# A change to a kernel

A Trainium2 kernel in raw Bass. Each change is traced through the code before it is run; then its result is given, and at the end why.

## The inputs

The reference program's inputs, by name, type and shape:

~~~text
L0_attn_x: float32 [4, 512, 128]
L0_attn_W_in: float32 [128, 512]
L0_attn_conv_w: float32 [256, 1, 4]
L0_attn_conv_b: float32 [256]
L0_attn_W_x: float32 [256, 40]
L0_attn_W_dt: float32 [8, 256]
L0_attn_b_dt: float32 [256]
L0_attn_A_log: float32 [256, 16]
L0_attn_D: float32 [256]
L0_attn_W_out: float32 [256, 128]
L0_ffn_gate_w: float32 [128, 32]
L0_ffn_gate_bias: float32 [32]
L0_ffn_shared_gate_w: float32 [128, 256]
L0_ffn_shared_down_w: float32 [128, 128]
L0_ffn_expert_gate_w: float32 [32, 128, 128]
L0_ffn_expert_down_w: float32 [32, 64, 128]
L1_attn_wq: float32 [128, 128]
L1_attn_wk: float32 [128, 128]
L1_attn_wv: float32 [128, 128]
L1_attn_wo: float32 [128, 128]
L1_attn_Aq: float32 [128, 8]
L1_attn_Bq: float32 [8, 128]
L1_attn_Av: float32 [128, 8]
L1_attn_Bv: float32 [8, 128]
L1_ffn_w_gate: int32 [384, 128]
L1_ffn_w_up: int32 [384, 128]
L1_ffn_w_down: int32 [128, 384]
~~~

## The kernel

This version passes the check below. Parts that the changes do not touch are left out, as marked.

~~~python
from contextlib import ExitStack
import numpy as np
import concourse.bass as bass
from concourse import mybir
F32 = mybir.dt.float32
BF16 = mybir.dt.bfloat16
I32 = mybir.dt.int32
U32 = mybir.dt.uint32
ALU = mybir.AluOpType
ACT = mybir.ActivationFunctionType
AX_X = mybir.AxisListType.X
P = 128
BATCH, SEQ = 4, 512
TILES = BATCH * SEQ // P
TPB = SEQ // P
HALVES = 2
STATES = 16
TAPS = 4
PAD = TAPS - 1
DT_RANK = 8
BC = 2 * STATES
PARTS = 3
EXPERTS, TOPK, EH = 32, 4, 64
PAIRS = EXPERTS // 2
SHARED = PAIRS
EPS = 1e-5
# ... lines 27 to 32 stand in the diff
HIDDEN, HID_CHUNKS = 384, 3
LORA_R, LORA_SCALE = 8, 32.0 / 8.0
QUANT = 1.0 / 127.0
N_STORES = 6
QUADS = 4
PERIODS = 16
W_SLOTS, REP_SLOTS = 4, 3
SCALE = float(DH) ** -0.5
# ... lines 41 to 47 stand in the diff
    COMB = 4
    stats = sb("stats", [P, TILES, 6])
    mean_var = sb("mean_var", [P, TILES, 2])
    std = sb("std", [P, TILES])
# ... lines 52 to 69 left out
    conv_b = sb("conv_b", [P, HALVES])
    LOW = BC
    W_x = sb("W_x", [P, HALVES, LOW + DT_RANK])
    W_dt = sb("W_dt", [LOW + DT_RANK, HALVES * P])
    b_dt = sb("b_dt", [P, HALVES])
    skip = sb("skip", [P, HALVES])
# ... lines 76 to 83 left out
    xtm, xnP, A = T["xtm"], T["xnP"], T["A"]
    u, sres, low = T["u"], T["sres"], T["low"]
    x_in = [sem(f"x_in{g}") for g in range(BATCH)]
    ident_in, small_in, win_in, proj_in = sem("ident_in"), sem("small_in"), sem("win_in"), sem("proj_in")
    eps_set, pads_set, a_ready, a_neg, tap_ready = (sem(n) for n in ("eps_set", "pads_set", "a_ready", "a_neg", "tap_ready"))
    stat_done, aggr_done, std_done, rstd_done, xn_ready, turned, xnT_ready = (sem(n) for n in (
        "stat_done", "aggr_done", "std_done", "rstd_done", "xn_ready", "turned", "xnT_ready"))
    logits_ready, scores_ready, top_done, route, comb_done, comb_turned, comb_ready = (sem(n) for n in (
        "logits_ready", "scores_ready", "top_done", "route", "comb_done", "comb_turned", "comb_ready"))
    xi_ready, res_ready, u_ready, sres_ready, low_kept, low_ready, z_ready = (sem(n) for n in (
        "xi_ready", "res_ready", "u_ready", "sres_ready", "low_kept", "low_ready", "z_ready"))
    conv_step, conv_ready, conv0_ready, u0_ready = (sem(n) for n in ("conv_step", "conv_ready", "conv0_ready",
                                                                     "u0_ready"))
    abs_done, expz_done, softlog_ready, zpos_done, delta_ready, skip_ready = (
        sem(n) for n in ("abs_done", "expz_done", "softlog_ready", "zpos_done", "delta_ready", "skip_ready"))
    du_ready = sem("du_ready")
# ... lines 100 to 108 left out
    def _(sp):
# ... lines 110 to 112 left out
        sp.dma_start(T["ident"][:], D["ident"]).then_inc(ident_in, 16)
        load_x(1)
        sp.dma_start(W_in[:], D["W_in"]).then_inc(win_in, 16)
        sp.dma_start(taps[:], D["taps"]).then_inc(win_in, 16)
        load_x(2)
        load_x(3)
        for dst, name in proj:
            sp.dma_start(dst, D[name]).then_inc(proj_in, 16)
        for dst, src in T["expert_loads"]:
            sp.dma_start(dst, src).then_inc(T["experts_in"], 16)
# ... lines 123 to 130 left out
        for dst, src in T["w1_loads"]:
            sp.dma_start(dst, src).then_inc(T["w1_in"], 16)
# ... lines 133 to 159 left out
    def _(pool):
        nc.gpsimd.memset(eps[:], EPS).then_inc(eps_set, 1)
        nc.gpsimd.memset(xnP[:, :, 0:PAD], 0.0).then_inc(pads_set, 1)
        for dst, name in small:
            pool.dma_start(dst[:], D[name]).then_inc(small_in, 16)
        pool.wait_ge(proj_in, 16 * n_proj)
        pool.wait_ge(ident_in, 16)
        for k in range(HALVES):
            nc.gpsimd.tensor_tensor(T["skip_diag"][:, k, :], T["ident"][:], skip[:, k:k + 1].to_broadcast([P, P]),
                                    ALU.mult).then_inc(skip_ready, 1)
        pool.wait_ge(skip_ready, HALVES)
    @block.scalar
    def _(act):
# ... lines 173 to 178 left out
        def keep_xnT(b):
            act.wait_ge(turned, b + 1)
            nc.scalar.copy(xnP[:, b, PAD:], bank[:, TURN + b, :]).then_inc(xnT_ready, 1)
        def gates(b):
# ... lines 183 to 185 left out
            nc.scalar.activation(sres[:, b], bank[:, RES:RES + 2, :], ACT.Silu).then_inc(sres_ready, 1)
# ... lines 187 to 237 left out
    def _(dve):
# ... lines 239 to 245 left out
        def normalise(b):
# ... lines 247 to 250 left out
            for n in range(b * TPB, (b + 1) * TPB):
                last = nc.vector.tensor_scalar(xn[:, n, :], xtm[:, n, :], mean_var[:, n, 0:1], rstd[:, n:n + 1],
                                               ALU.subtract, ALU.mult)
            last.then_inc(xn_ready, 1)
# ... lines 255 to 264 left out
        def convolve(b):
# ... lines 266 to 269 left out
            nc.vector.tensor_scalar(conv[:], xi, tap_columns[:, TAPS - 1:TAPS], None, ALU.mult).then_inc(conv_step, 1)
# ... lines 271 to 312 left out
        nc.vector.tensor_tensor(scores[:], scores[:], hit[:, 0], ALU.mult).then_inc(route, 1)
# ... lines 314 to 319 left out
        nc.vector.tensor_tensor(comb[:].rearrange("p n b e -> p b n e"), by_batch(scores[:]),
                                by_batch(winv[:].unsqueeze(2).to_broadcast([P, TILES, EXPERTS])),
                                ALU.mult).then_inc(comb_done, 1)
        for b in range(3, BATCH):
            convolve(b)
        def finish(b):
# ... lines 326 to 329 left out
            nc.vector.tensor_tensor(du[b], delta[b], u[:, b], ALU.mult).then_inc(du_ready, 1)
# ... lines 331 to 336 left out
        nc.vector.tensor_scalar(A[:], A[:], -1.0, None, ALU.mult).then_inc(a_neg, 1)
# ... lines 338 to 342 left out
    def _(pe):
        def turn(b):
            pe.wait_ge(xn_ready, b + 1)
            for n in range(TPB):
                last = nc.tensor.transpose(bank[:, TURN + b, n * P:(n + 1) * P], xn[:, b * TPB + n, :], T["ident"][:])
            last.then_inc(turned, 1)
        def in_proj(b, first):
# ... lines 350 to 355 left out
            for tap in range(TAPS):
                mm = nc.tensor.matmul(bank[:, XI, :], W_tap[:, tap, :], xnP[:, b, tap:tap + SEQ],
                                      start=(tap == 0), stop=(tap == TAPS - 1))
            mm.then_inc(conv0_ready, 1)
            if not first:
                pe.wait_ge(sres_ready, b)
            for k in range(HALVES):
                mm = nc.tensor.matmul(bank[:, RES + k, :], W_in[:, (2 + k) * P:(3 + k) * P], xnP[:, b, PAD:],
                                      start=True, stop=True)
            mm.then_inc(res_ready, 1)
        def b_and_c(b, first):
# ... lines 367 to 369 left out
            for k in range(HALVES):
                mm = nc.tensor.matmul(bank[0:LOW + DT_RANK, BCB, :], W_x[:, k, :], u[:, b, k, :],
                                      start=(k == 0), stop=(k == 1))
            mm.then_inc(low_ready, 1)
        def z(b):
# ... lines 375 to 377 left out
            for k in range(HALVES):
                mm = nc.tensor.matmul(bank[:, Z + k, :], W_dt[LOW:, k * P:(k + 1) * P], low[LOW:, b, :],
                                      start=True, stop=True)
            mm.then_inc(z_ready, 1)
# ... lines 382 to 392 left out
        for n in range(TILES):
            cols = slice(PAD + (n % TPB) * P, PAD + (n % TPB + 1) * P)
            last = nc.tensor.matmul(logits[:, n * EXPERTS:(n + 1) * EXPERTS], xnP[:, n // TPB, cols], gate_w[:],
                                    start=True, stop=True)
        last.then_inc(logits_ready, 1)
# ... lines 398 to 406 left out
        for n in range(TPB):
            last = nc.tensor.transpose(bank[:, COMB, n * P:(n + 1) * P], comb[:, n, :, :].rearrange("p b e -> p (b e)"), T["ident"][:])
        last.then_inc(comb_turned, 1)
# ... lines 410 to 412 left out
def load_c(sp, T, b, q):
    src = T["c_dram"][b, 4 * q:4 * q + 4, :].unsqueeze(0).to_broadcast([32, 4, SEQ])
    sp.dma_start(T["c_rep"][:, q, :], src).then_inc(T["c_in"][q], 16)
def load_weights(sp, T, n):
    e = n // PERIODS * EXPERTS + n % PERIODS * 2
    src = T["comb_dram"][e:e + 2, :].unsqueeze(0).to_broadcast([EH, 2, SEQ])
    sp.dma_start(T["w_rep"][:, n % W_SLOTS, :], src).then_inc(T["w_in"][n % W_SLOTS], 16)
def rep_of(n):
    return n // 8 * 2 + n % 2
def load_rows(sp, T, r, name):
    b, half, gp, slot = r // 4, r // 2 % 2, r % 2, r % REP_SLOTS
    for g in range(2):
        rows = T[name + "_dram"][b, half, 64 * gp + 32 * g:64 * gp + 32 * g + 32, :]
        sp.dma_start(T[name + "_rep"][:, slot, g, :], rows.unsqueeze(1).to_broadcast([32, 4, SEQ])
                     ).then_inc(T[name + "_in"][slot], 16)
# ... lines 428 to 434 stand in the diff
    N, M = PERIODS, PERIODS + 1
    NN, NX = BATCH * PERIODS, BATCH * HALVES
    A_SLOTS, C_SLOTS, G_SLOTS = 6, 4, 5
    dA = sb("dA", [P, A_SLOTS, 2, SEQ])
    h = sb("h", [P, 2, 2, SEQ])
    hC = sb("hC", [P, C_SLOTS, 2, SEQ])
# ... lines 441 to 443 left out
    weighted = sb("weighted", [P, 2, SEQ])
    B_ready, g_ready, v_ready, down_done, sums_done = (sem(n) for n in (
        "B_ready", "g_ready", "v_ready", "down_done", "sums_done"))
# ... lines 447 to 452 stand in the diff
    def last_period(r):
        return r // 2 * 8 + 6 + r % 2
    @block.sync
    def _(sp):
# ... lines 457 to 460 left out
        def next_du(r):
            if REP_SLOTS <= r < 4 * BATCH:
                sp.wait_ge(dBu_done, last_period(r - REP_SLOTS) + 1)
# ... lines 464 to 466 left out
        for n in range(1, NN):
# ... lines 468 to 477 left out
            if n + W_SLOTS - 1 < NN:
# ... lines 479 to 481 left out
            if n >= 11 and past % 2 == 0 and past < 2 * QUADS and b + 1 < BATCH:
                sp.wait_ge(hC_done, b * N + 10 + past)
                load_c(sp, T, b + 1, past // 2)
    @block.tensor
    def _(pe):
# ... lines 487 to 489 left out
        def spread_b(n):
            if n >= NN:
                return
            if n > 0:
                pe.wait_ge(dBu_done, n)
            nc.tensor.matmul(bank[:, B_BANK, :], T["sel_b"][:, n % 8 // 2, :], low[0:STATES, n // N, :], start=True,
                             stop=True).then_inc(B_ready, 1)
        def gate(x):
# ... lines 498 to 500 left out
            if x >= 2:
                pe.wait_ge(silu_ready, x - 1)
# ... lines 503 to 512 left out
        def down(x):
# ... lines 514 to 516 left out
            if i < SHARED:
                pe.wait_ge(weighted_done, b * N + i + 1)
                src = weighted[:, i % 2, :]
            else:
                pe.wait_ge(hidden_done, x + 1)
                src = hidden_shared[:]
            w = T["down"][:, i, :] if i < SHARED else T["shared_down"][:]
            nc.tensor.matmul(bank[:, O_BANK, :], w, src, start=(i == 0), stop=(i == SHARED)).then_inc(down_done, 1)
        def sums(m):
            if m < 0:
                return
            x, q = m // QUADS, m % QUADS
            if q == 0:
                if x > 0:
# ... lines 531 to 537 stand in the diff
            mm.then_inc(sums_done, 1)
        spread_b(0)
        gate(0)
        value(0)
        for x in range(1, 4):
            gate(x)
        for n in range(NN):
# ... lines 545 to 559 left out
            if i >= 2:
                down(x - 2)
            elif b > 0:
                down(x - 3)
# ... lines 564 to 573 stand in the diff
            if n >= NN:
                return
            r = rep_of(n)
            act.wait_ge(T["delta_in"][r % REP_SLOTS], 32 * (r // REP_SLOTS + 1))
            if n >= A_SLOTS:
                act.wait_ge(scan_done, n - A_SLOTS + 1)
# ... lines 580 to 584 left out
        def silu(x):
# ... lines 586 to 590 left out
            nc.scalar.activation(silu_g[:, x % G_SLOTS, :], bank[:, G_BANK + x % 2, :], ACT.Silu).then_inc(silu_ready, 1)
        def keep_y(x):
            act.wait_ge(sums_done, QUADS * (x + 1))
            nc.scalar.copy(u[:, x // 2, x % 2, :], bank[:, SUM, :]).then_inc(y_kept, 1)
        def keep_out(b):
            act.wait_ge(down_done, M * (b + 1))
            nc.scalar.copy(xnP[:, b, PAD:], bank[:, O_BANK, :]).then_inc(out_kept, 1)
# ... lines 598 to 601 left out
        for n in range(NN):
# ... lines 603 to 614 left out
                silu(x + 4)
                if i == N - 1:
                    silu(x + 5)
            if n % 8 == 1 and n > 1:
# ... lines 619 to 625 stand in the diff
    def _(dve):
        def expert_hidden(x):
            b, i = x // M, x % M
            dve.wait_ge(v_ready, x + 1)
            dve.wait_ge(silu_ready, x + 1)
# ... lines 631 to 638 left out
            nc.vector.tensor_tensor(dst, silu_g[:, x % G_SLOTS, :], bank[:, V_BANK, :], ALU.mult).then_inc(hidden_done, 1)
# ... lines 640 to 642 left out
        for n in range(NN):
# ... lines 644 to 646 left out
            if n > 0:
                dve.wait_ge(scan_done, n)
            spread = bank[:, B_BANK, :].unsqueeze(1).to_broadcast([P, 2, SEQ])
            nc.vector.tensor_tensor(bank[:, DBU:DBU + 2, :], du_rep[:, r % REP_SLOTS], spread, ALU.mult
                                    ).then_inc(dBu_done, 1)
            if i == N - 1:
                expert_hidden(x)
            dve.wait_ge(dBu_done, n + 1)
            dve.wait_ge(dA_ready, n + 1)
            if n >= 2:
                dve.wait_ge(hC_done, n - 1)
# ... lines 658 to 663 stand in the diff
            pool.wait_ge(y_kept, x + 1)
            y = u[:, x // 2, x % 2, :]
# ... lines 666 to 677 stand in the diff
                pool.wait_ge(down_done, unit(n - 2) + 1)
            nc.gpsimd.tensor_tensor(weighted[:, i % 2, :], hidden[:, i % 2, :], w_rep[:, n % W_SLOTS, :],
# ... lines 680 to 687 stand in the diff
        src = T[name][b].rearrange("h r c t -> h (r c) t")
        src = src[GH * g:GH * (g + 1)].rearrange("h r t -> r h t")
        sp.dma_start(rows[QK0:QK1, g, :, :], src).then_inc(T["stack_in"][g], 16)
# ... lines 691 to 699 stand in the diff
    C, NX = HID_CHUNKS, BATCH * HID_CHUNKS
    NQ = TPB
    PCOLS = sum(SEQ - j * P for j in range(NQ))
    first = [sum(SEQ - i * P for i in range(j)) for j in range(NQ + 1)]
    G, NT = GROUPS, BATCH * GROUPS
    v_all = sb("v_all", [P, TILES, P])
    v_aug = sb("v_aug", [P, 2, TPB, GH, 32])
    q_rows, k_rows, q_free = T["q_rows"], T["k_rows"], T["q_free"]
    qk_parts = sb("qk_parts", [P, 2, 2, PARTS, SEQ], BF16)
    mixed = sb("mixed", [P, 2, SEQ])
    w_int = sb("w_int", [P, 3, HIDDEN], I32)
    w_ffn = sb("w_ffn", [P, 3, HIDDEN])
# ... lines 712 to 726 left out
    rowmax = sb("rowmax", [P, NQ, GH])
    negmax = sb("negmax", [P, NQ, GH])
    negrest = sb("negrest", [P, NQ, GH])
    neg_parts = sb("neg_parts", [P, 2, NQ, PARTS, GH], BF16)
    neg_t = sb("neg_t", [PARTS * GH, 2, SEQ], BF16)
    probs = sb("probs", [P, 2, GH, PCOLS])
    avT = sb("avT", [P, SEQ])
    inv_sum = sb("inv_sum", [P, NQ, GH])
    att = sb("att", [P, NQ, P])
    attT = sb("attT", [P, SEQ])
    result = sb("result", [P, NQ, P])
# ... lines 738 to 745 stand in the diff
        "hg_ready", "hv_ready", "silu1_ready", "hid_done", "down_ready", "x2_done"))
    rot_ready, rope_done, v_ready, v_kept, turn_step = (sem(n) for n in (
        "rot_ready", "rope_done", "v1_ready", "v_kept", "turn_step"))
    parts_ready = [sem(f"parts_ready{k}") for k in range(2)]
    parts_out = [sem(f"parts_out{b}") for b in range(BATCH)]
    stack_in = T["stack_in"]
    m_in = [sem(f"m_in{k}") for k in range(2)]
    s1_ready, max_done, neg_step, neg_ready, m_turned, neg_t_ready = (sem(n) for n in (
        "s1_ready", "max_done", "neg_step", "neg_ready", "m_turned", "neg_t_ready"))
    v_set, s2a_ready, s2b_ready, p_a, p_b, av_done, avT_ready, av_turned, inv_done, att_done = (sem(n) for n in (
        "v_set", "s2a_ready", "s2b_ready", "p_a", "p_b", "av_done", "avT_ready", "av_turned", "inv_done", "att_done"))
    att_turned, attT_ready, o_ready, result_ready, result_out = (sem(n) for n in (
        "att_turned", "attT_ready", "o_ready", "result_ready", "result_out"))
    chunks = ([(0, (0, 1, 2, 3)), (1, (0, 1)), (1, (2, 3))] + [(i, (hl,)) for i in (2, 3) for hl in range(GH)])
    NCH = len(chunks)
    EARLY = 2 * NCH
    out_dram = out.rearrange("b (n p) c -> b p n c", p=P)
    block = ctx.enter_context(nc.Block())
    def s1_bank(n):
        return S1 + (n % 2 if n < EARLY else (n - EARLY) % S1_BANKS)
    def s1_before(n):
        for k in range(n - 1, -1, -1):
            if s1_bank(k) == s1_bank(n):
# ... lines 769 to 780 stand in the diff
    def _(sp):
        sp.dma_start(cos[:], D["cos"]).then_inc(table_in, 16)
        sp.dma_start(sin[:], D["sin"]).then_inc(table_in, 16)
        sp.dma_start(w_int[:], D["w_ffn"]).then_inc(wint_in, 16)
        sp.dma_start(w_o[:], D["wo"]).then_inc(wo_in, 16)
        def store_parts(b):
# ... lines 787 to 791 left out
            for c, part, n in ((0, 0, 3), (3, 1, 2), (5, 2, 1)):
                dst = T["k_stack"][b, :, :, c:c + n, :].rearrange("h r c t -> (h r) c t")
                src = qk_parts[:, b % 2, 1, part:part + 1, :].to_broadcast([P, n, SEQ])
                sp.dma_start(dst, src).then_inc(parts_out[b], 16)
        def place_max(t):
            sp.wait_ge(neg_t_ready, t + 1)
            for rows in (q_rows, q_free):
                sp.dma_start(rows[QK1:QK2, t % G, :, :], neg_t[:, t % 2, :]).then_inc(m_in[t % 2], 16)
        def store(b):
            sp.wait_ge(result_ready, b + 1)
# ... lines 802 to 809 stand in the diff
            load_stack(sp, T, t)
        store_parts(1)
        store_parts(2)
        place_max(0)
        store_parts(3)
        for s in range(NT + 2):
            t = s + 3
            if G <= t < NT:
                if t % G == 0:
                    sp.wait_ge(parts_out[t // G], 16 * N_STORES)
                sp.wait_ge(s2b_ready, s * GH)
# ... lines 821 to 827 left out
    def _(pool):
# ... lines 829 to 833 left out
        def split(b, k):
            x, rest = rot_c[:, k, :], rot_s[:, k, :]
            hi, mid, low = (qk_parts[:, b % 2, k, m, :] for m in range(PARTS))
# ... lines 837 to 842 left out
            nc.gpsimd.tensor_copy(hi, x).then_inc(turn_step, 1)
            pool.wait_ge(turn_step, step + 2)
            nc.gpsimd.tensor_tensor(rest, x, hi, ALU.subtract).then_inc(turn_step, 1)
# ... lines 846 to 849 left out
        def gather(t):
            if t >= 2:
                pool.wait_ge(av_done, t - 1)
            b, g = t // G, t % G
            pool.wait_ge(v_kept, b + 1)
            for hl in range(GH):
                c = (GH * g + hl) * DH
# ... lines 857 to 861 left out
        for t in range(NT):
            gather(t)
        pool.wait_ge(v_set, NT)
    @block.tensor
# ... lines 866 to 874 stand in the diff
                pe.wait_ge(x1_ready, b)
            for n in range(TPB):
                mm = nc.tensor.transpose(bank[:, MIXED, n * P:(n + 1) * P], mixed[:, b % 2, n * P:(n + 1) * P],
                                         ident[:])
            mm.then_inc(mixed_turned, 1)
        def turn_xn(b):
# ... lines 881 to 885 left out
            for n in range(TPB):
                mm = nc.tensor.transpose(bank[:, XN[b % 2], n * P:(n + 1) * P], u[:, b, 0, n * P:(n + 1) * P], ident[:])
            mm.then_inc(turned, 1)
        def rotated(b, k):
            if b >= BATCH:
                return
# ... lines 892 to 898 stand in the diff
                mm = nc.tensor.matmul(bank[:, ROT_BANK + j, :], w[:], xnT[:, b, :], start=True, stop=True)
            mm.then_inc(rot_ready, 1)
        def gate(x):
            if x >= NX:
# ... lines 903 to 907 left out
            else:
                pe.wait_ge(silu_ready, x)
            nc.tensor.matmul(bank[:, HG_BANK, :], w_ffn[:, 0, m * P:(m + 1) * P], xnT[:, b, :],
# ... lines 911 to 919 stand in the diff
        def value(b):
            if b == 0:
                pe.wait_ge(mixed_ready, BATCH)
            else:
                pe.wait_ge(x2_done, b)
            for n in range(TPB):
                mm = nc.tensor.matmul(bank[:, VAL_BANK, n * P:(n + 1) * P], xnT[:, b, n * P:(n + 1) * P], w_v[:],
                                      start=True, stop=True)
            mm.then_inc(v_ready, 1)
        def down(b):
            pe.wait_ge(hid_done, (b + 1) * C)
            pe.wait_ge(v_kept, b + 1)
            for n in range(TPB):
                for m in range(C):
                    mm = nc.tensor.matmul(bank[:, X_BANK, n * P:(n + 1) * P], hid[:, m, n * P:(n + 1) * P],
                                          w_ffn[:, 2, m * P:(m + 1) * P], start=(m == 0), stop=(m == C - 1))
            mm.then_inc(down_ready, 1)
        def max_chunk(t, n):
            if t >= NT:
                return
            if n == 0:
                pe.wait_ge(stack_in[t % G], 48 * (t // G + 1))
            i, heads = chunks[n]
            done = t * NCH + n
            if done == 0:
                pe.wait_ge(x1_ready, BATCH)
                pe.wait_ge(xnT_ready, BATCH)
                pe.wait_ge(rows_in, 64)
            if done == EARLY:
                pe.wait_ge(silu_ready, NX)
# ... lines 950 to 954 left out
            for s, hl in enumerate(heads):
                for rows, lo, hi in ((q_free, 0, i * P), (q_rows, i * P, width)):
                    if lo < hi:
                        mm = nc.tensor.matmul(dst[:, s * width + lo:s * width + hi],
                                              rows[0:QK1, t % G, hl, i * P:(i + 1) * P],
                                              k_rows[0:QK1, t % G, hl, lo:hi], start=True, stop=True)
            mm.then_inc(s1_ready, 1)
        def early(b, k):
            for n in early_chunks(b, k):
                max_chunk(n // NCH, n % NCH)
        def turn_max(t):
# ... lines 966 to 974 left out
            if t > G and t % G == 2:
                pe.wait_ge(attT_ready, t // G)
            for i in range(NQ):
                src = neg_parts[:, t % 2, i].rearrange("p j h -> p (j h)")
                mm = nc.tensor.matmul(bank[0:PARTS * GH, M_BANK, i * P:(i + 1) * P], src, identb[:],
                                      start=True, stop=True)
            mm.then_inc(m_turned, 1)
        def scores(t, hl, half):
            if t >= NT:
                return
            h = t * GH + hl
            if hl == 0 and half == 0:
                pe.wait_ge(m_in[t % 2], 32 * (t // 2 + 1))
            if h > 0:
                pe.wait_ge((p_a, p_b)[half], h)
# ... lines 990 to 996 stand in the diff
                    if lo < hi:
                        mm = nc.tensor.matmul(bank[:, S2 + min(j, 2), at + lo - j * P:at + hi - j * P],
                                              k_rows[0:QK2, t % G, hl, j * P:(j + 1) * P],
                                              rows[0:QK2, t % G, hl, lo:hi], start=True, stop=True)
            mm.then_inc((s2a_ready, s2b_ready)[half], 1)
        def values(t, tiles):
            if not 0 <= t < NT:
                return
            if tiles[0] == 0:
                pe.wait_ge(v_set, t + 1)
# ... lines 1007 to 1013 stand in the diff
                    mm = nc.tensor.matmul(bank[32 * hl:32 * hl + 32, AV_BANK, j * P:SEQ], v_aug[:, t % 2, j, hl, :],
                                          probs[:, t % 2, hl, first[j]:first[j + 1]],
                                          start=(j == 0), stop=(j == NQ - 1))
            if tiles[-1] == NQ - 1:
                mm.then_inc(av_done, 1)
        def turn_values(t):
# ... lines 1020 to 1025 left out
            if t >= G and t % G == 0:
                pe.wait_ge(result_ready, t // G)
            for n in range(NQ):
                mm = nc.tensor.transpose(bank[:, T_BANK, n * P:(n + 1) * P], avT[:, n * P:(n + 1) * P], ident[:])
            mm.then_inc(av_turned, 1)
        def turn_att(b):
            pe.wait_ge(att_done, b * G + G)
            pe.wait_ge(neg_t_ready, min((b + 1) * G + 2, NT))
            for n in range(NQ):
                mm = nc.tensor.transpose(bank[:, M_BANK, n * P:(n + 1) * P], att[:, n, :], ident[:])
            mm.then_inc(att_turned, 1)
        def project(b):
            pe.wait_ge(attT_ready, b + 1)
            pe.wait_ge(neg_t_ready, min((b + 1) * G + 3, NT))
            for n in range(NQ):
                mm = nc.tensor.matmul(bank[:, T_BANK, n * P:(n + 1) * P], attT[:, n * P:(n + 1) * P], w_o[:],
                                      start=True, stop=True)
            mm.then_inc(o_ready, 1)
        pe.wait_ge(T["w1_in"], 16 * T["n_w1"])
        for k in range(2):
# ... lines 1046 to 1057 stand in the diff
        up(0)
        turn_xn(1)
        turn_mixed(2)
        gate(1)
# ... lines 1062 to 1067 left out
        turn_mixed(3)
        down(0)
        gate(3)
        up(3)
        rotated(1, 0)
        value(1)
# ... lines 1074 to 1086 stand in the diff
            rotated(b, 0)
            up(C * b)
            early(b, 0)
            gate(C * b + 1)
            early(b, 1)
# ... lines 1092 to 1094 left out
            early(b, 2)
            rotated(b, 1)
            up(C * b + 1)
            early(b, 3)
            gate(C * b + 2)
            early(b, 4)
            up(C * b + 2)
            early(b, 5)
            early(b, 6)
            down(b)
            early(b, 7)
# ... lines 1106 to 1138 left out
    def _(act):
# ... lines 1140 to 1145 left out
        def keep_xnT(b):
            act.wait_ge(turned, b + 1)
            nc.scalar.copy(xnT[:, b, :], bank[:, XN[b % 2], :]).then_inc(xnT_ready, 1)
        def silu(x):
# ... lines 1150 to 1152 left out
            if x >= C:
                act.wait_ge(hid_done, x - C + 1)
            nc.scalar.activation(silu_g[:, x % C, :], bank[:, HG_BANK, :], ACT.Silu).then_inc(silu_ready, 1)
# ... lines 1156 to 1159 left out
        def keep_max(t):
# ... lines 1161 to 1165 left out
            nc.scalar.copy(neg_t[:, t % 2, :], bank[0:PARTS * GH, M_BANK, :]).then_inc(neg_t_ready, 1)
        def exps(t, hl, half):
# ... lines 1168 to 1172 left out
            if half == 0:
                act.wait_ge(s2a_ready, h + 1)
                src = bank[:, S2:S2 + 2, :].rearrange("p a c -> p (a c)")[:, 0:first[2]]
                nc.scalar.activation(probs[:, t % 2, hl, 0:first[2]], src, ACT.Exp, scale=SCALE).then_inc(p_a, 1)
# ... lines 1177 to 1225 left out
            exps(s, 2, 1)
            keep_values(s - 1)
            exps(s, 3, 0)
            exps(s, 3, 1)
# ... lines 1230 to 1239 stand in the diff
            xs = xtm[:, b * TPB:(b + 1) * TPB, :]
            nc.vector.tensor_tensor(xs, xs, bank[:, MIXED, :].rearrange("p (n c) -> p n c", c=P),
                                    ALU.add).then_inc(x1_ready, 1)
            dve.wait_ge(x1_ready, b + 1)
# ... lines 1244 to 1248 left out
        def normalise_input(b):
# ... lines 1250 to 1253 left out
            for n in range(b * TPB, (b + 1) * TPB):
                xn = u[:, b, 0, (n - b * TPB) * P:(n - b * TPB + 1) * P]
                ins = nc.vector.tensor_scalar(xn, xtm[:, n, :], mean_var[:, n, 0:1], rstd[:, n:n + 1], ALU.subtract,
                                              ALU.mult)
            ins.then_inc(xn_ready, 1)
        def lora_weights():
            dve.wait_ge(lora_ready, 1)
            for w, k in ((w_q, 0), (w_v, 1)):
                nc.vector.scalar_tensor_tensor(out=w[:], in0=bank[:, LORA, k * P:(k + 1) * P], scalar=LORA_SCALE,
                                               in1=w[:], op0=ALU.mult, op1=ALU.add).then_inc(w_ready, 1)
            dve.wait_ge(w_ready, 2)
            for w, ws in ((w_q, w_qs), (w_k, w_ks)):
                nc.vector.tensor_copy(ws[:, 0::2], w[:, 1::2]).then_inc(w_ready, 1)
                nc.vector.tensor_copy(ws[:, 1::2], w[:, 0::2]).then_inc(w_ready, 1)
        def rope(b, k):
# ... lines 1269 to 1276 left out
            nc.vector.tensor_tensor(rot_c[:, k, :], bank[:, ROT_BANK, :], cos[:], ALU.mult).then_inc(rope_done, 1)
            nc.vector.tensor_tensor(rot_s[:, k, :], bank[:, ROT_BANK + 1, :], sin[:], ALU.mult).then_inc(rope_done, 1)
        def hidden(x):
            b, m = x // C, x % C
            dve.wait_ge(silu_ready, x + 1)
# ... lines 1282 to 1284 left out
            nc.vector.tensor_tensor(hid[:, m, :], silu_g[:, m, :], bank[:, HV_BANK, :], ALU.mult).then_inc(hid_done, 1)
        def add_ffn(b):
            dve.wait_ge(down_ready, b + 1)
            xs = xtm[:, b * TPB:(b + 1) * TPB, :]
            nc.vector.tensor_tensor(xs, xs, bank[:, X_BANK, :].rearrange("p (n c) -> p n c", c=P),
                                    ALU.add).then_inc(x2_done, 1)
        def reduce_chunk(t, n):
# ... lines 1292 to 1297 left out
            src = bank[:, s1_bank(done), 0:len(heads) * width].rearrange("p (h k) -> p h k", k=width)
            nc.vector.reduce_max(rowmax[:, i, heads[0]:heads[-1] + 1], src, AX_X).then_inc(max_done, 1)
        def split_max(t):
            if t >= NT:
                return
            dve.wait_ge(max_done, (t + 1) * NCH)
            nc.vector.tensor_scalar(negmax[:], rowmax[:], -1.0, None, ALU.mult).then_inc(neg_step, 1)
# ... lines 1305 to 1307 left out
            hi, mid, low = (neg_parts[:, t % 2, :, j, :] for j in range(PARTS))
            nc.vector.tensor_copy(hi, negmax[:]).then_inc(neg_step, 1)
            dve.wait_ge(neg_step, 4 * t + 2)
            nc.vector.tensor_tensor(negrest[:], negmax[:], hi, ALU.subtract).then_inc(neg_step, 1)
# ... lines 1312 to 1315 left out
        def early(b, k):
            for n in early_chunks(b, k):
                reduce_chunk(n // NCH, n % NCH)
                if n % NCH == NCH - 1:
                    split_max(n // NCH)
        def normalise(t):
            if not 0 <= t < NT:
                return
            g = t % G
            dve.wait_ge(av_turned, t + 1)
            src = bank[:, T_BANK, :].rearrange("p (n h d) -> p n h d", n=NQ, h=GH)
            nc.vector.reciprocal(inv_sum[:], src[:, :, :, DH]).then_inc(inv_done, 1)
            dve.wait_ge(inv_done, t + 1)
            if g == 0 and t > 0:
                dve.wait_ge(att_turned, t // G)
            dst = att[:, :, g * GH * DH:(g + 1) * GH * DH].rearrange("p n (h d) -> p n h d", h=GH)
            nc.vector.tensor_tensor(dst, src[:, :, :, 0:DH], inv_sum[:].unsqueeze(3).to_broadcast([P, NQ, GH, DH]),
                                    ALU.mult).then_inc(att_done, 1)
        def finish(b):
            dve.wait_ge(o_ready, b + 1)
            if b > 0:
                dve.wait_ge(result_out, 16 * b)
# ... lines 1338 to 1346 stand in the diff
        statistics(1)
        mix_outputs(3)
        normalise_input(1)
        rope(0, 0)
# ... lines 1351 to 1355 left out
        hidden(2)
        statistics(3)
        add_ffn(0)
        normalise_input(3)
# ... lines 1360 to 1371 stand in the diff
            hidden(C * b)
            early(b, 0)
            early(b, 1)
            early(b, 2)
            rope(b, 1)
            hidden(C * b + 1)
            early(b, 3)
            early(b, 4)
            hidden(C * b + 2)
            early(b, 5)
            early(b, 6)
            add_ffn(b)
            early(b, 7)
        for s in range(NT + 2):
# ... lines 1386 to 1393 left out
            for n in range(8, NCH):
                reduce_chunk(s + 2, n)
            split_max(s + 2)
# ... lines 1397 to 1403 stand in the diff
        tensors(ctx, {
            "xtm": ([P, TILES, P], F32), "ident": ([P, P], F32), "identb": ([P, P], BF16),
            "u": ([P, BATCH, HALVES, SEQ], F32), "xnP": ([P, BATCH, PAD + SEQ], F32),
            "w_out": ([P, HALVES, P], F32), "w_q": ([P, P], F32), "w_k": ([P, P], F32), "w_v": ([P, P], F32),
            "lora_a": ([LORA_R, 2, P], F32), "lora_b": ([LORA_R, 2, P], F32)})
        T["w1_loads"] = [(T["lora_a"][:, 0, :], D["Aq_t"]), (T["lora_a"][:, 1, :], D["Av_t"]),
                         (T["lora_b"][:, 0, :], D["Bq"]), (T["lora_b"][:, 1, :], D["Bv"]),
                         (T["w_q"][:], D["wq"]), (T["w_k"][:], D["wk"]), (T["w_v"][:], D["wv"])]
        T["n_w1"] = len(T["w1_loads"])
        T["w1_in"] = ctx.enter_context(nc.semaphore("w1_in"))
        T["experts_in"] = ctx.enter_context(nc.semaphore("experts_in"))
        with ExitStack() as layer0:
            loaded = {
                "sel_b": ([STATES, QUADS, P], F32), "sel_sum": ([P, 32], F32),
# ... lines 1418 to 1420 left out
            tensors(layer0, {
                "A": ([P, HALVES, QUADS, QUADS], F32), "sres": ([P, BATCH, HALVES, SEQ], F32),
                "last_delta": ([P, HALVES, SEQ], F32), "last_du": ([P, HALVES, SEQ], F32),
                "low": ([BC + DT_RANK, BATCH, SEQ], F32), "skip_diag": ([P, HALVES, P], F32),
                "delta_rep": ([P, REP_SLOTS, 2, SEQ], F32), "du_rep": ([P, REP_SLOTS, 2, SEQ], F32),
                "c_rep": ([P, QUADS, SEQ], F32), "w_rep": ([P, W_SLOTS, SEQ], F32)})
            for name, shape in (("c_dram", (BATCH, STATES, SEQ)), ("comb_dram", (BATCH * EXPERTS, SEQ)),
                                ("delta_dram", (BATCH, HALVES, P, SEQ)), ("du_dram", (BATCH, HALVES, P, SEQ))):
                T[name] = nc.dram_tensor(name, shape, F32, kind="Internal").ap()
            for name, n in (("c_out", 2), ("delta_out", BATCH), ("du_out", BATCH), ("c_in", QUADS), ("w_in", W_SLOTS),
                            ("delta_in", REP_SLOTS), ("du_in", REP_SLOTS)):
                T[name] = [layer0.enter_context(nc.semaphore(f"{name}{k}")) for k in range(n)]
            T["comb_out"] = layer0.enter_context(nc.semaphore("comb_out"))
# ... lines 1434 to 1438 left out
        with ExitStack() as last:
# ... lines 1440 to 1442 left out
            T["stack_in"] = [last.enter_context(nc.semaphore(f"stack_in{g}")) for g in range(GROUPS)]
            with ExitStack() as stage:
                layer1(nc, D, T, out, stage)
def kernel(**inputs):
    import ml_dtypes
    import numpy as np
# ... lines 1449 to 1451 left out
    I = {k: np.asarray(v) for k, v in inputs.items()}
    bf16 = ml_dtypes.bfloat16
    def halves(a):
        return a.reshape((HALVES, P) + a.shape[1:]).swapaxes(0, 1)
    ident = np.eye(P, dtype=np.float32)
    sel_b = np.zeros((STATES, QUADS, 32, QUADS), np.float32)
    for r in range(STATES):
        sel_b[r, r // QUADS, :, r % QUADS] = 1
    sel_sum = np.repeat(np.eye(32, dtype=np.float32), QUADS, axis=0)
    packed = lambda a: a.reshape(HALVES, 4, 32, QUADS, 4).transpose(2, 4, 0, 3, 1).reshape(P, HALVES, QUADS, 4)
# ... lines 1462 to 1464 left out
    theta = (np.arange(SEQ, dtype=np.float32)[:, None]
             / np.float32(10000.0) ** (np.arange(0, DH, 2, dtype=np.float32) / DH)[None, :])
    spread = lambda t: np.tile(np.repeat(t.T, 2, axis=0), (HEADS, 1))
    sign = np.tile(np.array([-1, 1], np.float32), P // 2)[:, None]
    row, at = np.arange(QK0)[:, None], (np.arange(SEQ) % P)[None, :]
    k_mask = np.where(at == 2 * row, 2.0 ** -48, np.where(at == 2 * row + 1, 2.0 ** 48, 0.0))
    q_mask = np.where(at < 2 * row, -2.0 ** 78, np.where(at == 2 * row, -2.0 ** -18, 0.0))
    ffn = np.stack([I["L1_ffn_w_gate"].T, I["L1_ffn_w_up"].T,
# ... lines 1473 to 1480 stand in the diff
        "taps": np.broadcast_to(I["L0_attn_conv_w"][0:P, 0, :].T[None], (P, TAPS, P)),
        "conv_b": halves(I["L0_attn_conv_b"]), "tap_columns": I["L0_attn_conv_w"][P:, 0, :],
        "W_x": np.concatenate([w_x[:, :, DT_RANK:], w_x[:, :, 0:DT_RANK]], axis=2), "W_dt": I["L0_attn_W_dt"],
        "b_dt": halves(I["L0_attn_b_dt"]), "a_log": packed(I["L0_attn_A_log"]), "D": halves(I["L0_attn_D"]),
        "W_out": halves(I["L0_attn_W_out"]), "gate_w": I["L0_ffn_gate_w"],
        "gate_bias": np.broadcast_to(I["L0_ffn_gate_bias"][None, :], (P, EXPERTS)),
# ... lines 1487 to 1489 left out
        "ident": ident, "identb": ident.astype(bf16), "sel_b": sel_b.reshape(STATES, QUADS, P), "sel_sum": sel_sum,
        "iota": np.broadcast_to(np.arange(EXPERTS, dtype=np.float32)[None, :], (P, EXPERTS)),
    }
    nc = bacc.Bacc("TRN2", target_bir_lowering=False, num_devices=1)
    feed, D = {}, {}
    for name, a in arrays.items():
        a = np.ascontiguousarray(a)
        feed["in_" + name] = a
        D[name] = nc.dram_tensor("in_" + name, a.shape, mb.dt.from_np(a.dtype), kind="ExternalInput").ap()
    out = nc.dram_tensor("out_0", (BATCH, SEQ, P), mb.dt.float32, kind="ExternalOutput").ap()
    program(nc, D, out)
    r = run_bass_kernel_spmd(nc, [feed], core_ids=[0])
    return r.results[0]["out_0"]
~~~

## The check

Each version is built for the chip and then run in the instruction-level simulator with its race detector on. The run must end, and the outputs must be finite and agree with the reference within bounds. A version can fail by a data race, a semaphore race, a deadlock, NaN or inf, wrong values, a read of memory that it has not written, or a refusal by the build. The simulator fills memory that was never written with NaN and refuses most reads of bytes that still belong to an earlier tile.

## Change 1, to the kernel above

~~~diff
--- before.py
+++ after.py
@@ -27,6 +27,7 @@
 HEADS, DH = 16, 8
 GROUPS, GH = 4, 4
 COMBOS = 6
+MAMBA = (3, 6, 4, 5)
 QK0 = 64
 QK1 = QK0 + COMBOS * DH
 QK2 = QK1 + PARTS
@@ -41,7 +42,7 @@
 def prepare(nc, D, T, ctx):
     sb = lambda n, s, d=F32: ctx.enter_context(nc.sbuf_tensor(n, s, d))
     sem = lambda n: ctx.enter_context(nc.semaphore(n))
-    bank = ctx.enter_context(nc.psum_tensor("bank0", [P, 8, 512], F32))
+    bank = T["bank"]
     XI, RES, BCB, Z = 0, 2, 5, 6
     TURN, LOGITS = 4, 5
     logits = bank[:, LOGITS, :]
@@ -428,7 +429,7 @@
 def mix(nc, T, ctx):
     sb = lambda n, s, d=F32: ctx.enter_context(nc.sbuf_tensor(n, s, d))
     sem = lambda n: ctx.enter_context(nc.semaphore(n))
-    bank = ctx.enter_context(nc.psum_tensor("bank1", [P, 8, 512], F32))
+    bank = T["bank"]
     DBU, SUM, B_BANK, V_BANK, O_BANK, G_BANK = 0, 2, 3, 4, 5, 6
     xnP, A, u, sres, low = T["xnP"], T["A"], T["u"], T["sres"], T["low"]
     delta_rep, du_rep, c_rep, w_rep = T["delta_rep"], T["du_rep"], T["c_rep"], T["w_rep"]
@@ -447,6 +448,7 @@
     dA_ready, silu_ready, out_kept, y_kept = (sem(n) for n in ("dA_ready", "silu_ready", "out_kept", "y_kept"))
     zero_set, dBu_done, scan_done, hidden_done = (sem(n) for n in ("zero_set", "dBu_done", "scan_done", "hidden_done"))
     hC_done, weighted_done, y_done = (sem(n) for n in ("hC_done", "weighted_done", "y_done"))
+    hC_last, y_last, mamba_done = (sem(n) for n in ("hC_last", "y_last", "mamba_done"))
     block = ctx.enter_context(nc.Block())
     def unit(n):
         return n // N * M + n % N
@@ -531,7 +533,7 @@
                     pe.wait_ge(y_kept, x)
                 nc.tensor.matmul(bank[:, SUM, :], T["skip_diag"][:, x % 2, :], u[:, x // 2, x % 2, :], start=True,
                                  stop=False)
-            pe.wait_ge(hC_done, 2 * m + 2)
+            pe.wait_ge(hC_done, min(2 * m + 2, NN - 1))
             for g in range(4):
                 mm = nc.tensor.matmul(bank[32 * g:32 * g + 32, SUM, :], T["sel_sum"][:],
                                       hC[:, (2 * m + g // 2) % C_SLOTS, g % 2, :], start=False, stop=(q == QUADS - 1))
@@ -564,10 +566,21 @@
                 if i == 1:
                     down(x - 2)
             value(x + 2 if i == N - 1 else x + 1)
+        def mamba(b):
+            pe.wait_ge(y_done, HALVES * (b + 1))
+            for k in range(HALVES):
+                nc.tensor.matmul(bank[:, MAMBA[b], :], T["w_out"][:, k, :], u[:, b, k, :], start=(k == 0), stop=(k == 1)
+                                 ).then_inc(mamba_done, 1)
         last = BATCH * M - 1
+        pe.wait_ge(dBu_done, NN)
+        mamba(0)
+        pe.wait_ge(hC_last, 1)
         sums(NN // 2 - 1)
         for x in range(last - 2, last + 1):
             down(x)
+        pe.wait_ge(silu_ready, last)
+        mamba(1)
+        pe.wait_ge(mamba_done, 2 * HALVES)
     @block.scalar
     def _(act):
         def decay(n):
@@ -619,7 +632,6 @@
                 keep_y(n // 8 - 1)
             if i == 1 and n > 1:
                 keep_out(n // N - 1)
-        keep_y(NX - 1)
         keep_out(BATCH - 1)
         act.wait_ge(out_kept, BATCH)
     @block.vector
@@ -658,6 +670,16 @@
             nc.vector.tensor_tensor_scan(row(h[:, n % 2]), row(dA[:, n % A_SLOTS]), row(bank[:, DBU:DBU + 2, :]), 0.0,
                                          ALU.mult, ALU.add).then_inc(scan_done, 1)
             expert_hidden(x + 1 if i == N - 1 else x)
+        last = NN - 1
+        dve.wait_ge(scan_done, NN)
+        dve.wait_ge(T["c_in"][QUADS - 1], 16 * BATCH)
+        dve.wait_ge(sums_done, (last - C_SLOTS) // 2 + 1)
+        nc.vector.tensor_tensor(hC[:, last % C_SLOTS], h[:, last % 2],
+                                c_rep[:, QUADS - 1, :].unsqueeze(1).to_broadcast([P, 2, SEQ]), ALU.mult).then_inc(hC_last, 1)
+        dve.wait_ge(sums_done, QUADS * NX)
+        nc.vector.tensor_tensor(u[:, BATCH - 1, 1, :], bank[:, SUM, :], sres[:, BATCH - 1, 1, :], ALU.mult
+                                ).then_inc(y_last, 1)
+        dve.wait_ge(y_last, 1)
     @block.gpsimd
     def _(pool):
         def gated(x):
@@ -666,12 +688,13 @@
             nc.gpsimd.tensor_tensor(y, y, sres[:, x // 2, x % 2, :], ALU.mult).then_inc(y_done, 1)
         for n in range(NN):
             b, i, q, x = n // N, n % N, n % 8 // 2, unit(n)
-            pool.wait_ge(scan_done, n + 1)
-            pool.wait_ge(T["c_in"][q], 16 * (b + 1))
-            if n >= C_SLOTS:
-                pool.wait_ge(sums_done, (n - C_SLOTS) // 2 + 1)
-            nc.gpsimd.tensor_tensor(hC[:, n % C_SLOTS], h[:, n % 2],
-                                    c_rep[:, q, :].unsqueeze(1).to_broadcast([P, 2, SEQ]), ALU.mult).then_inc(hC_done, 1)
+            if n < NN - 1:
+                pool.wait_ge(scan_done, n + 1)
+                pool.wait_ge(T["c_in"][q], 16 * (b + 1))
+                if n >= C_SLOTS:
+                    pool.wait_ge(sums_done, (n - C_SLOTS) // 2 + 1)
+                nc.gpsimd.tensor_tensor(hC[:, n % C_SLOTS], h[:, n % 2],
+                                        c_rep[:, q, :].unsqueeze(1).to_broadcast([P, 2, SEQ]), ALU.mult).then_inc(hC_done, 1)
             pool.wait_ge(hidden_done, x + 1)
             pool.wait_ge(T["w_in"][n % W_SLOTS], 16 * (n // W_SLOTS + 1))
             if n >= 2:
@@ -680,8 +703,7 @@
                                     ALU.mult).then_inc(weighted_done, 1)
             if n % 8 == 2 and n > 2:
                 gated(n // 8 - 1)
-        gated(NX - 1)
-        pool.wait_ge(y_done, NX)
+        pool.wait_ge(y_done, NX - 1)
 def load_stack(sp, T, t):
     b, g = t // GROUPS, t % GROUPS
     for rows, name in ((T["q_rows"], "q_stack"), (T["k_rows"], "k_stack"), (T["q_free"], "q_stack")):
@@ -691,9 +713,9 @@
 def layer1(nc, D, T, out, ctx):
     sb = lambda n, s, d=F32: ctx.enter_context(nc.sbuf_tensor(n, s, d))
     sem = lambda n: ctx.enter_context(nc.semaphore(n))
-    bank = ctx.enter_context(nc.psum_tensor("bank2", [P, 8, 512], F32))
-    MAMBA, MIXED, XN, LORA = 3, 0, (1, 7), 7
-    HG_BANK, ROT_BANK, HV_BANK, X_BANK, VAL_BANK = 2, 3, 5, 6, 6
+    bank = T["bank"]
+    MIXED, XN, LORA = 0, (1, 7), 7
+    HG_BANK, ROT_BANK, HV_BANK, X_BANK, VAL_BANK = 2, 3, 6, 5, 5
     S1, S1_BANKS, S2, AV_BANK, M_BANK, T_BANK = 0, 3, 3, 6, 7, 7
     xtm, ident, identb, xnP, u = T["xtm"], T["ident"], T["identb"], T["xnP"], T["u"]
     w_q, w_k, w_v, lora_a, lora_b = T["w_q"], T["w_k"], T["w_v"], T["lora_a"], T["lora_b"]
@@ -738,8 +760,8 @@
     table_in, wint_in, rows_in, wo_in, eps_set, ones_set = (sem(n) for n in (
         "table_in", "wint_in", "rows_in", "wo_in", "eps1_set", "ones_set"))
     lora_ready, w_ready, w_cast = (sem(n) for n in ("lora_ready", "w_ready", "w_cast"))
-    mamba_ready, mixed_ready, mixed_turned, x1_ready = (sem(n) for n in (
-        "mamba_ready", "mixed_ready", "mixed_turned", "x1_ready"))
+    mamba_later, mixed_ready, mixed_turned, x1_ready = (sem(n) for n in (
+        "mamba_later", "mixed_ready", "mixed_turned", "x1_ready"))
     stat_done, aggr_done, std_done, rstd_done, xn_ready, turned, xnT_ready = (sem(n) for n in (
         "stat1_done", "aggr1_done", "std1_done", "rstd1_done", "xn1_ready", "turned1", "xnT1_ready"))
     hg_ready, hv_ready, silu_ready, hid_done, down_ready, x2_done = (sem(n) for n in (
@@ -769,12 +791,8 @@
                 return k
         return None
     def early_chunks(b, k):
-        if b == 1:
-            return [k - 4] if k >= 4 else []
-        if b == 0:
-            return []
-        n = 4 + 9 * (b - 2) + k
-        return [n] if k < 7 else [n, n + 1]
+        n = NCH * (b - 2) + (0, 2, 3, 4, 6, 7, 8, 9)[k]
+        return range(n, n + (2, 1, 1, 2, 1, 1, 1, 2)[k])
     def batch_of(t):
         return t // G if 0 <= t < NT and t % G == G - 1 else None
     @block.sync
@@ -802,8 +820,7 @@
             sp.dma_start(out_dram[b], result[:]).then_inc(result_out, 16)
         for rows, name, lo, hi in ((q_rows, "q_mask", 0, QK0), (k_rows, "k_mask", 0, QK0), (q_free, "no_mask", 0, QK0),
                                    (k_rows, "ones", QK1, QK2)):
-            src = D[name].unsqueeze(1).to_broadcast([hi - lo, G * GH, SEQ])
-            sp.dma_start(rows[lo:hi].rearrange("p g h t -> p (g h) t"), src).then_inc(rows_in, 16)
+            sp.dma_start(rows[lo:hi].rearrange("p g h t -> p (g h t)"), D[name]).then_inc(rows_in, 16)
         store_parts(0)
         sp.wait_ge(parts_out[0], 16 * N_STORES)
         for t in range(G):
@@ -866,9 +883,9 @@
     def _(pe):
         def mamba(b):
             for k in range(HALVES):
-                mm = nc.tensor.matmul(bank[:, MAMBA + b, :], T["w_out"][:, k, :], u[:, b, k, :],
+                mm = nc.tensor.matmul(bank[:, MAMBA[b], :], T["w_out"][:, k, :], u[:, b, k, :],
                                       start=(k == 0), stop=(k == 1))
-            mm.then_inc(mamba_ready, 1)
+            mm.then_inc(mamba_later, 1)
         def turn_mixed(b):
             pe.wait_ge(mixed_ready, b + 1)
             if b >= 1:
@@ -892,7 +909,7 @@
             pe.wait_ge(xnT_ready, b + 1)
             if b + k == 0:
                 pe.wait_ge(w_ready, 6)
-                pe.wait_ge(mixed_ready, 2)
+                pe.wait_ge(mixed_ready, 3)
             else:
                 pe.wait_ge(rope_done, 2 * (2 * b + k))
             for j, w in enumerate(((w_q, w_qs), (w_k, w_ks))[k]):
@@ -911,9 +928,7 @@
                              start=True, stop=True).then_inc(hg_ready, 1)
         def up(x):
             b, m = x // C, x % C
-            if x == 0:
-                pe.wait_ge(mixed_ready, 3)
-            else:
+            if x > 0:
                 pe.wait_ge(hid_done, x)
             nc.tensor.matmul(bank[:, HV_BANK, :], w_ffn[:, 1, m * P:(m + 1) * P], xnT[:, b, :],
                              start=True, stop=True).then_inc(hv_ready, 1)
@@ -990,7 +1005,7 @@
             elif half == 0:
                 pe.wait_ge(rope_done, 4 * BATCH)
             else:
-                pe.wait_ge(hid_done, NX)
+                pe.wait_ge(x2_done, BATCH)
             for j in (2 * half, 2 * half + 1):
                 at = 2 * P if j == 3 else 0
                 for rows, lo, hi in ((q_rows, j * P, (j + 1) * P), (q_free, (j + 1) * P, SEQ)):
@@ -1007,7 +1022,7 @@
                 if t > 0:
                     pe.wait_ge(avT_ready, t)
                 else:
-                    pe.wait_ge(x2_done, BATCH)
+                    pe.wait_ge(hid_done, NX)
                 pe.wait_ge(p_b, (t + 1) * GH)
             for j in tiles:
                 for hl in range(GH):
@@ -1046,12 +1061,10 @@
             mm = nc.tensor.matmul(bank[:, LORA, k * P:(k + 1) * P], lora_a[:, k, :], lora_b[:, k, :],
                                   start=True, stop=True)
         mm.then_inc(lora_ready, 1)
-        mamba(0)
-        mamba(1)
         turn_mixed(0)
         mamba(2)
+        turn_mixed(1)
         mamba(3)
-        turn_mixed(1)
         turn_xn(0)
         rotated(0, 0)
         gate(0)
@@ -1074,13 +1087,9 @@
         gate(4)
         turn_xn(3)
         up(4)
-        early(1, 4)
         rotated(1, 1)
-        early(1, 5)
         gate(5)
-        early(1, 6)
         up(5)
-        early(1, 7)
         down(1)
         gate(6)
         for b in range(2, BATCH):
@@ -1230,10 +1239,10 @@
     @block.vector
     def _(dve):
         def mix_outputs(b):
-            dve.wait_ge(mamba_ready, b + 1)
             if b >= 2:
+                dve.wait_ge(mamba_later, b - 1)
                 dve.wait_ge(mixed_turned, b - 1)
-            nc.vector.tensor_tensor(mixed[:, b % 2, :], xnP[:, b, PAD:], bank[:, MAMBA + b, :],
+            nc.vector.tensor_tensor(mixed[:, b % 2, :], xnP[:, b, PAD:], bank[:, MAMBA[b], :],
                                     ALU.add).then_inc(mixed_ready, 1)
         def statistics(b):
             dve.wait_ge(mixed_turned, b + 1)
@@ -1338,9 +1347,9 @@
             nc.vector.tensor_tensor(result[:], xtm[:, b * TPB:(b + 1) * TPB, :],
                                     bank[:, T_BANK, :].rearrange("p (n c) -> p n c", c=P),
                                     ALU.add).then_inc(result_ready, 1)
-        lora_weights()
         mix_outputs(0)
         mix_outputs(1)
+        lora_weights()
         statistics(0)
         mix_outputs(2)
         normalise_input(0)
@@ -1360,12 +1369,8 @@
         hidden(3)
         rope(1, 0)
         hidden(4)
-        early(1, 4)
         rope(1, 1)
-        early(1, 5)
-        early(1, 6)
         hidden(5)
-        early(1, 7)
         add_ffn(1)
         for b in range(2, BATCH):
             rope(b, 0)
@@ -1397,7 +1402,7 @@
         dve.wait_ge(result_ready, BATCH)
 def program(nc, D, out):
     with ExitStack() as ctx:
-        T = {}
+        T = {"bank": ctx.enter_context(nc.psum_tensor("bank", [P, 8, 512], F32))}
         def tensors(stack, table):
             for name, (shape, dt) in table.items():
                 T[name] = stack.enter_context(nc.sbuf_tensor(name, shape, dt))
@@ -1473,8 +1478,8 @@
                     I["L1_ffn_w_down"].T.reshape(HID_CHUNKS, P, P).swapaxes(0, 1).reshape(P, HIDDEN)], axis=1)
     arrays = {
         "cos": spread(np.cos(theta)), "sin": spread(np.sin(theta)) * sign,
-        "q_mask": q_mask.astype(bf16), "k_mask": k_mask.astype(bf16), "no_mask": np.zeros((QK0, SEQ), bf16),
-        "ones": np.ones((PARTS, SEQ), bf16), "w_ffn": ffn,
+        "q_mask": np.tile(q_mask, (1, HEADS)).astype(bf16), "k_mask": np.tile(k_mask, (1, HEADS)).astype(bf16),
+        "no_mask": np.zeros((QK0, HEADS * SEQ), bf16), "ones": np.ones((PARTS, HEADS * SEQ), bf16), "w_ffn": ffn,
         "Aq_t": I["L1_attn_Aq"].T, "Av_t": I["L1_attn_Av"].T, "Bq": I["L1_attn_Bq"], "Bv": I["L1_attn_Bv"],
         "wq": I["L1_attn_wq"], "wk": I["L1_attn_wk"], "wv": I["L1_attn_wv"], "wo": I["L1_attn_wo"],
         "x": I["L0_attn_x"], "W_in": I["L0_attn_W_in"],
~~~

### Trace

1. The diff, in order.
 - Global `MAMBA = (3, 6, 4, 5)`; all three stages share `T["bank"]`.
 - `mix`: new semaphores `hC_last`, `y_last`, `mamba_done`; the last `sums` wait is capped; PE computes `mamba(0)` into bank 3 and `mamba(1)` into bank 6.
 - `mix`: ACT drops `keep_y(7)`; DVE takes the last hC product and last gating; Pool skips hC at n=63 and `gated(7)`.
 - `layer1`: HV moves 5 to 6, X and VAL 6 to 5; `early_chunks` is rewritten; mask loads use one wide row; mamba(2) and mamba(3) use banks 4 and 5.
 - `layer1`: waits change in `rotated`, `up`, `scores`, `values`; PE and DVE orders change; early work leaves batch 1.
 - `program` and `arrays`: one PSUM tensor; mask arrays are tiled over HEADS.

2. PSUM allocation. One [128, 8, 512] fp32 tensor takes 8 × 2 KiB = 16 KiB per partition, exactly PSUM. The three printed stage allocations are gone, so nothing printed asks for a ninth bank.

3. `sums` at the end of `mix`. NN=64. For m=30 the wait is min(62, 63)=62. For m=31 it is min(64, 63)=63, and slot 3 (n=63) comes from DVE, covered by `pe.wait_ge(hC_last, 1)`. Slot 2 is n=62, covered by 63. Pool raises `hC_done` for n=0..62, 63 times. The scan at n=63 needs n-1=62.

4. Can DVE overwrite hC slot 3 too early? Its previous content is n=59, read by m=29. `dve.wait_ge(sums_done, (last - C_SLOTS) // 2 + 1)` is 59//2+1=30, reached when sums(29) completes. The scan is covered by `scan_done` 64, the last C load by `c_in[3]` at 64. h slot 63%2=1 and q=3 match the old Pool arithmetic.

5. Can PE and DVE wait on each other? PE reaches `hC_last` after `dBu_done` 64 and `y_done` 2. DVE's product needs sums only to 29; sums(30) was inside the PE loop and needs n=61. Pool at n=63 no longer waits for the scan, but `hidden_done` 67 is raised by `expert_hidden(66)`, before DVE's tail. No cycle.

6. Final y. Sums 0..31 give 32 increments; DVE waits for QUADS*NX=32, then reads bank 2 and `sres`, writing `u[:, 3, 1]`. One PSUM input is legal. The skip matmul that read this u slice completes before 32. ACT's `keep_y` runs at n=9..57, x=0..6, seven times; sums(28) needs `y_kept` 7. Pool gates at n=10..58, seven times, and waits for NX-1=7. `y_last` is awaited on DVE.

7. The early mamba matmuls. mamba(0) needs y_done 2 and writes bank 3, last read by dBu at n=63; `dBu_done` 64 closes that. mamba(1) needs y_done 4 and bank 6, G_BANK+0. The last even gate is x=66, so `silu_ready` 67 covers it; x=67 is in bank 7. keep_out reads bank 5 meanwhile. `mamba_done` reaches 4 and is awaited. The load of `w_out` is left out, so its covering wait cannot be printed; it is absent from w1_loads, so the old layer1 use also needed a load from an earlier stage.

8. Start of `layer1`. Do banks 3 and 6 survive to the DVE reads? PE first writes LORA bank 7, MIXED bank 0, mamba(2) bank 4 and mamba(3) bank 5. `rotated(0, 0)` writes banks 3 and 4 after `mixed_ready` 3, which includes reads of MAMBA[0]=3 and MAMBA[2]=4. `up(0)` follows on the same queue, so bank 6, read at mixed_ready 2, is free. `value(0)` waits for mixed_ready 4 before touching bank 5.

9. The reordered starts. DVE: mix 0, mix 1, lora, statistics(0), mix 2. mix 2 waits for `mamba_later` 1 and `mixed_turned` 1, both from PE before turn_mixed(1). turn_mixed(1) waits for x1_ready 1 from statistics(0), which precedes mix 2. mix 3 waits for 2 and 2. The mamba waits for b=0,1 are replaced by completion waits inside the previous block. lora still precedes normalise_input(1), which feeds bank 7's turn_xn(1).

10. Later owners of the swapped banks. scores half 1 first writes bank 5 after `x2_done` 4; each down(b) waited for `v_kept` b+1, so VAL reads are covered too. values writes bank 6 after `hid_done` NX=12, the last HV read. down after value in bank 5 keeps its v_kept wait, value(b) its x2_done wait.

11. `early_chunks`. NCH=1+2+8=11, EARLY=22. b=2 gives 0,1 | 2 | 3 | 4,5 | 6 | 7 | 8 | 9,10; b=3 adds 11, ending at 21. Every chunk appears once and in order.
 - Chunks 0,1 use banks 0,1; chunk 2 waits for reduction 0, which DVE does after hidden(6), fed by gate(6) and up(6).
 - Chunks 4,5 need reductions 2,3, both before DVE's rope(b, 1).
 - Chunk 6 needs reduction 4, after hidden(7), whose gate and up are already issued.
 - Chunks 9,10 need reductions 7,8, before add_ffn. No cycle follows.
 - split_max(0) moves to b=2, k=7; the position of turn_max(0) is left out, so its order cannot be checked directly.

12. Waits lost with the batch 1 chunks: x1_ready 4, xnT_ready 4, rows_in 64, stack_in. Chunk 0 carries them to b=2. gate(6) reads `xnT[:, 2]` before rotated(2, 0) waits for xnT_ready 3; the former chunk at (1, 4) had covered it. The gate's remaining waits are left out. The printed `silu_ready` 6 gives the PSUM order and may also follow ACT's copy of batch 2. This stays a risk, not a finding.

13. Mask loads. `rows[lo:hi]` flattened has G*GH*SEQ=16*512=8192 elements per partition; np.tile by HEADS=16 gives (64, 8192), and ones is (3, 8192). Repeating over head blocks equals the old broadcast. Four loads raise rows_in to 64. A row is 16 KiB of bf16, far from the descriptor limit the Trainium skill gives for DMA.

14. Weighing. No printed line gives a fault. The riskiest new access is mamba(1) keeping its result in bank 6 across the stage boundary: `silu_ready` 67 closes its write, and `mixed_ready` 3, awaited before up(0), protects it until read. The remaining doubt lies in gate(6) and the unseen position of turn_max(0). The forecast is a pass.

Verdict before the run: it passes the check (chance of passing: 80 in 100).

### Result

The version passed the check. It also gave the right result on a Trainium2 chip.

## Why change 1 passed

A near version read memory that it had not written, or went out of bounds:

~~~text
RuntimeError: Attempt to read data for psum tensor bank2 (id: 3) accessed memory that's potentially conflicting with
  - bank1 (line 432, 
~~~

From that version to this one:

~~~diff
--- before.py
+++ after.py
@@ -43,5 +43,5 @@
     sb = lambda n, s, d=F32: ctx.enter_context(nc.sbuf_tensor(n, s, d))
     sem = lambda n: ctx.enter_context(nc.semaphore(n))
-    bank = ctx.enter_context(nc.psum_tensor("bank0", [P, 8, 512], F32))
+    bank = T["bank"]
     XI, RES, BCB, Z = 0, 2, 5, 6
     TURN, LOGITS = 4, 5
@@ -430,5 +430,5 @@
     sb = lambda n, s, d=F32: ctx.enter_context(nc.sbuf_tensor(n, s, d))
     sem = lambda n: ctx.enter_context(nc.semaphore(n))
-    bank = ctx.enter_context(nc.psum_tensor("bank1", [P, 8, 512], F32))
+    bank = T["bank"]
     DBU, SUM, B_BANK, V_BANK, O_BANK, G_BANK = 0, 2, 3, 4, 5, 6
     xnP, A, u, sres, low = T["xnP"], T["A"], T["u"], T["sres"], T["low"]
@@ -714,5 +714,5 @@
     sb = lambda n, s, d=F32: ctx.enter_context(nc.sbuf_tensor(n, s, d))
     sem = lambda n: ctx.enter_context(nc.semaphore(n))
-    bank = ctx.enter_context(nc.psum_tensor("bank2", [P, 8, 512], F32))
+    bank = T["bank"]
     MIXED, XN, LORA = 0, (1, 7), 7
     HG_BANK, ROT_BANK, HV_BANK, X_BANK, VAL_BANK = 2, 3, 6, 5, 5
@@ -1403,5 +1403,5 @@
 def program(nc, D, out):
     with ExitStack() as ctx:
-        T = {}
+        T = {"bank": ctx.enter_context(nc.psum_tensor("bank", [P, 8, 512], F32))}
         def tensors(stack, table):
             for name, (shape, dt) in table.items():
~~~

The change lets PSUM contents cross a stage boundary. At the end of `mix`, `mamba(0)` and `mamba(1)` write banks 3 and 6, and `layer1` reads them in `mix_outputs` through `bank[:, MAMBA[b], :]`, with no matmul of its own for b = 0 and 1.

The line that keeps this legal is `T = {"bank": ctx.enter_context(nc.psum_tensor("bank", [P, 8, 512], F32))}`, together with `bank = T["bank"]` in all three stages: writer and reader use the same tensor. The near version allocated `bank1` in `mix` and `bank2` in `layer1`. Its message refuses a read "for psum tensor bank2" because the memory potentially conflicts with `bank1`. The read is likely the one in `mix_outputs(0)`; the message is cut before it names an instruction. The rule comes from the message and the stated check: the simulator refuses most reads, under a new tensor, of bytes that still belong to an earlier one.

Before the change nothing crossed: `layer1` computed all four mamba products itself under `bank2`.

Order is closed separately. `pe.wait_ge(dBu_done, NN)` frees bank 3, `pe.wait_ge(silu_ready, last)` with last = 67 frees bank 6, and `pe.wait_ge(mamba_done, 2 * HALVES)` holds the block until all four matmuls complete. `pe.wait_ge(mixed_ready, 3)` in `rotated` then precedes any new write to bank 3 and, in queue order, to bank 6.

The trace in hindsight. The forecast was right. Steps 7 and 8 decided the order: banks 3 and 6 are free when written, complete at 4 increments, and stay intact until `mixed_ready` reaches 3. Step 2 treated the shared tensor only as a space question, "nothing printed asks for a ninth bank", and no step says that the common name is what makes the read across stages legal. Step 7 rested on the left-out load of `w_out`, step 11 on the unseen place of `turn_max(0)`, step 12 on left-out waits of `gate`. The simulator pass settles these doubts for its check; the correct chip result fits but proves no order.

To carry over. When a result in PSUM is moved to be produced in one stage and read in the next, check that both stages reach it through one allocation, as well as that the last use before the write and the first reuse after the read are waited for.
